# A change to a kernel

A Trainium2 kernel in raw Bass. Each change is traced through the code before it is run; then its result is given, and at the end why.

## The inputs

The reference program's inputs, by name, type and shape:

~~~text
x: float32 [8, 512, 256]
ctx_1024: float32 [8, 512, 256]
mask_Bx1xS2_bf1: bool [8, 1, 512]
L0_xattn_Wk: float32 [256, 256]
L0_xattn_bk: float32 [256]
L0_xattn_Wv: float32 [256, 256]
L0_xattn_bv: float32 [256]
L0_xattn_Wq: float32 [256, 256]
L0_xattn_bq: float32 [256]
L0_xattn_Wo: float32 [256, 256]
L0_xattn_bo: float32 [256]
L0_ffn_ln1_g: float32 [256]
L0_ffn_ln1_b: float32 [256]
L0_ffn_ln2_g: float32 [256]
L0_ffn_ln2_b: float32 [256]
L0_ffn_w_qkv: float32 [256, 768]
L0_ffn_w_o: float32 [256, 256]
L0_ffn_w_gate: float32 [256, 8]
L0_ffn_w1: float32 [8, 256, 1024]
L0_ffn_b1: float32 [8, 1024]
L0_ffn_w2: float32 [8, 1024, 256]
L0_ffn_b2: float32 [8, 256]
L1_xattn_Wq: float32 [256, 256]
L1_xattn_bq: float32 [256]
L1_xattn_Wk: float32 [256, 256]
L1_xattn_bk: float32 [256]
L1_xattn_Wv: float32 [256, 256]
L1_xattn_bv: float32 [256]
L1_ffn_w_gate: int32 [768, 256]
L1_ffn_w_up: int32 [768, 256]
L1_ffn_w_down: int32 [256, 768]
~~~

## The kernel

This version passes the check below. Parts that the changes do not touch are left out, as marked.

~~~python
import numpy as np
import concourse.bass as bass
from concourse import mybir
from contextlib import ExitStack
F32 = mybir.dt.float32
BF16 = mybir.dt.bfloat16
I32 = mybir.dt.int32
U8 = mybir.dt.uint8
U32 = mybir.dt.uint32
F16 = mybir.dt.float16
ALU = mybir.AluOpType
ACT = mybir.ActivationFunctionType
AX = mybir.AxisListType
ds = bass.ds
P = 128
B, S, D = 8, 512, 256
TT = S // P
DC = D // P
H, HD = 16, 16
HP = 32
GH = 4
NG = H // GH
G_ALL = B * NG
EPS = 1e-5
NEG = -1e30
E_N, FF = 8, 1024
FC = FF // P
NT = B * TT
TE = 256
CHOSEN = 2
XSCALE = 16.0
TILES = CHOSEN * B * S // TE + E_N - 1
WSCALE = 64.0
# ... lines 34 to 37 left out
    def __init__(self, eng, sem):
        self.eng, self.sem, self.n = eng, sem, 0
# ... lines 40 to 46 left out
class Ctx:
    def __init__(self, nc, tag, stack):
        self.nc, self.tag, self.stack, self.sems = nc, tag, stack, []
    def sb(self, name, shape, dt=F32):
        return self.stack.enter_context(self.nc.sbuf_tensor(f"{self.tag}_{name}", shape, dt))
    def ps(self, name, shape, dt=F32):
        return self.stack.enter_context(self.nc.psum_tensor(f"{self.tag}_{name}", shape, dt))
    def sem(self, name):
        self.sems.append(self.stack.enter_context(self.nc.semaphore(f"{self.tag}_{name}")))
        return self.sems[-1]
# ... lines 57 to 59 left out
MC = 60000.0
NSC = 1024.0
PRODUCTS = ((0, 0), (0, 1), (1, 0))
LOW, HIGH = 1, 0
def v_at(b, t, h):
    return ((b * TT + t) * H + h) * HC
def v_view(vall):
    return vall[:, 0:B * TT * VROW].rearrange("p (b t h c) -> p b (t h) c", b=B, t=TT, h=H)
def identity(pool, tile, set_done, count):
    pool.memset(tile[:], 0.0).then_inc(set_done, 1)
    pool.wait_ge(set_done, count)
    pool.affine_select(out=tile[:], in_=tile[:], compare_op=ALU.not_equal, fill=1.0, base=0,
                       pattern=[[-1, P]], channel_multiplier=1).then_inc(set_done, 1)
# ... lines 73 to 88 left out
def transposes(pe, psT, src, ident):
    for t in range(TT):
        for d in range(DC):
# ... lines 92 to 98 stand in the diff
    yT = c.sb("yT", [P, 2, DC, S], F16)
    pk = [c.sb(f"pk{p}", [P, 2, 2, DC, S], F16) for p in range(2)]
    wf, w16 = c.sb("wf", [P, DC, 3, D]), c.sb("w16", [P, 2, DC, 3, D], F16)
    bk, bq, bv = c.sb("bk", [P, DC]), c.sb("bq", [P, DC]), c.sb("bv", [P, 2, D])
# ... lines 103 to 109 stand in the diff
    const_in, w_in, m_in, m_out = c.sem("const_in"), c.sem("w_in"), c.sem("m_in"), c.sem("m_out")
    x_in, c_in, qk_out = ([c.sem(f"{n}{p}") for p in range(2)] for n in ("x_in", "c_in", "qk_out"))
    (set_done, m_ready, wh_ready, wl_ready, bias_ready, ch_ready, ctx_ready, x_read, var_ready, va_ready, rstd_ready,
     y_ready, t_ps, yh_ready, yT_ready, k_ps, kh_ready, kl_ready, q_ps, qh_ready, ql_ready, v_ps, v_free) = (
        c.sem(n) for n in ("set_done", "m_ready", "wh_ready", "wl_ready", "bias_ready", "ch_ready", "ctx_ready",
# ... lines 115 to 120 stand in the diff
            def load(n):
                if n >= 2:
                    sp.wait_ge(y_ready, n - 1)
                sp.dma_start(xin[n % 2][:], scr["x_src"][n].rearrange("(t p) d -> p t d", p=P)
                             ).then_inc(x_in[n % 2], 16)
                if n >= 2:
                    sp.wait_ge(ctx_ready, n - 1)
                sp.dma_start(cin[n % 2][:], scr["c_src"][n].rearrange("(c p) s -> p c s", p=P)
                             ).then_inc(c_in[n % 2], 16)
# ... lines 130 to 132 left out
            for tile, src in ((bk[:], w["bk"]), (bq[:], w["bq"]), (bv[:, 0, :], w["bv"]), (bv[:, 1, :], w["bv"])):
                sp.dma_start(tile, src).then_inc(const_in, 16)
            sp.dma_start(m8[:], w["mask"]).then_inc(m_in, 16)
            load(1)
            sp.wait_ge(m_ready, 1)
            sp.dma_start(scr["mask"], row[:]).then_inc(m_out, 16)
            for n in range(B):
                if n + 2 < B:
                    load(n + 2)
                for k, ready in ((KK, kl_ready), (QQ, ql_ready)):
# ... lines 143 to 159 stand in the diff
                if n >= 2:
                    pool.wait_ge(t_ps, n - 1)
# ... lines 162 to 227 left out
        def _(act):
            def context_high(n):
# ... lines 230 to 232 left out
                act.copy(ctx[n % 2][:, HIGH], cin[n % 2][:]).then_inc(ch_ready, 1)
            act.wait_ge(w_in, 48)
            for d in range(DC):
                act.mul(w16[:, HIGH, d], wf[:, d], WS16).then_inc(wh_ready, 1)
            context_high(0)
            act.wait_ge(bias_ready, 2)
            for n in range(B):
                par = n % 2
                if n >= 2:
                    act.wait_ge(qk_out[par], 32 * (n // 2))
# ... lines 243 to 249 left out
                act.mul(yT[:, HIGH].rearrange("p c s -> p (c s)"), psT[:], YS4).then_inc(yh_ready, 1)
                if n + 1 < B:
                    context_high(n + 1)
                for u in range(DC):
                    act.wait_ge(q_ps, n * DC + u + 1)
                    act.activation(pk[par][:, QQ, HIGH, u, :], psQ[u][:], ACT.Identity, bias=bq[:, u:u + 1]
                                   ).then_inc(qh_ready, 1)
# ... lines 257 to 263 stand in the diff
                for u in range(DC):
                    if n > 0:
                        pe.wait_ge(kl_ready, (n - 1) * DC + u + 1)
                    wide(pe, psK[u][:], w16, KK, u, ctx[par]).then_inc(k_ps, 1)
# ... lines 268 to 270 left out
                transposes(pe, psT, y[par], ident[:]).then_inc(t_ps, 1)
# ... lines 272 to 277 left out
                for u in range(DC):
# ... lines 279 to 285 stand in the diff
    pk = [c.sb(f"pk{p}", [P, 2, 2, DC, S], F16) for p in range(2)]
# ... lines 287 to 289 left out
    bk, bq, bv = c.sb("bk", [P, DC]), c.sb("bq", [P, DC]), c.sb("bv", [P, 2, D])
# ... lines 291 to 297 stand in the diff
    x_in, x_out, qk_out = ([c.sem(f"{n}{p}") for p in range(2)] for n in ("x_in", "x_out", "qk_out"))
    (set_done, g_ready, wh_ready, wl_ready, bias_ps, bias_ready, xb_ready, o_ready, xo_ready, x_read, var_ready,
     va_ready, rstd_ready, y_ready, y1_ready, t_ps, t_free, yh_ready, yT_ready, k_ps, kh_ready, kl_ready, q_ps,
     qh_ready, ql_ready, v_ps, v_free) = (
        c.sem(n) for n in ("set_done", "g_ready", "wh_ready", "wl_ready", "bias_ps", "bias_ready", "xb_ready",
# ... lines 303 to 310 left out
    with nc.Block() as block:
        @block.sync
        def _(sp):
            def load(n):
                if n >= 2:
                    sp.wait_ge(xo_ready, 2 * (n - 1))
                sp.dma_start(xin[n % 2][:], scr["x_src"][n].rearrange("(t p) d -> p t d", p=P)
                             ).then_inc(x_in[n % 2], 16)
# ... lines 319 to 326 left out
            for n in range(B):
# ... lines 328 to 330 left out
                for tile, dst in ((xo, scr["x_dst"]), (y1, scr["y_dst"])):
                    sp.dma_start(dst[n].rearrange("(t p) d -> p t d", p=P), tile[n % 2][:]).then_inc(x_out[n % 2], 16)
                for k, ready in ((KK, kl_ready), (QQ, ql_ready)):
# ... lines 334 to 347 stand in the diff
                pool.wait_ge(x_in[n % 2], 16 * (n // 2 + 1))
                pool.tensor_tensor(xin[n % 2][:], xin[n % 2][:], bo[:].unsqueeze(1).to_broadcast([P, TT, D]), ALU.add
# ... lines 350 to 352 left out
            for n in range(B):
# ... lines 354 to 360 left out
                for k, tile, ready in ((1, y, y_ready), (0, y1, y1_ready)):
# ... lines 362 to 365 left out
                                                  rstd[:, k, t:t + 1], ALU.subtract, ALU.mult)
# ... lines 367 to 372 stand in the diff
                par = n % 2
# ... lines 374 to 437 left out
        def _(act):
# ... lines 439 to 450 left out
            for n in range(B):
# ... lines 452 to 458 left out
                if n >= 2:
                    act.wait_ge(qk_out[par], 32 * (n // 2))
# ... lines 461 to 466 left out
        def _(pe):
            def turn(m):
                if m == 1:
                    pe.wait_ge(o_ready, 1)
                elif m >= 2:
                    pe.wait_ge(yT_ready, m - 1)
                transposes(pe, psT, oall[:, m], ident[:]).then_inc(t_ps, 1)
            def out_proj(m):
# ... lines 475 to 479 left out
                for v in range(2):
                    for t in (2 * v, 2 * v + 1):
                        for d in range(DC):
# ... lines 483 to 489 stand in the diff
                for u in range(DC):
# ... lines 491 to 501 left out
            for n in range(B):
# ... lines 503 to 505 left out
                transposes(pe, psT, y[n % 2], ident[:]).then_inc(t_ps, 1)
# ... lines 507 to 515 left out
                if n + 2 < B:
                    turn(n + 2)
                for k, psX, made, low in ((KK, psK, k_ps, kl_ready), (QQ, psQ, q_ps, ql_ready)):
                    for u in range(DC):
# ... lines 520 to 557 stand in the diff
        c.sem(n) for n in ("s_ps", "s_free", "e_ps", "p_ready", "pv_done", "part_done", "nparts_ready", "nT_ps",
                           "nrow_ready", "oT_ready", "o_ps", "rc_ready", "on_ready"))
    ZROWS = TILES * TE // G_ALL
    ZR = 3
    assert ZROWS * G_ALL == TILES * TE and ZROWS % ZR == 0
# ... lines 563 to 646 stand in the diff
                if G + 1 < G_ALL:
                    shift_rows(G + 1)
# ... lines 649 to 733 stand in the diff
                    shifted(G, j)
                    if G + LA < G_ALL:
                        score(G + LA, j)
                    if j == 1 and G > 0:
# ... lines 738 to 753 stand in the diff
                act.wait_ge(pv_done, TT * (G + 1))
                if G >= 2:
                    act.wait_ge(o_ps, G - 1)
                act.copy(oT[G % 2][:], psO[:]).then_inc(oT_ready, 1)
# ... lines 758 to 837 stand in the diff
    xres = c.sb("xres", [P, TT, D])
# ... lines 839 to 841 left out
    ident = c.sb("ident", [P, P])
# ... lines 843 to 855 left out
    const_in, set_done = c.sem("const_in"), c.sem("set_done")
    x_in, xfs_out, gate_out, ob_out = ([c.sem(f"{n}{p}") for p in range(2)] for n in (
        "x_in", "xfs_out", "gate_out", "ob_out"))
    (stats_done, agg_done, u_ps, o_ready, x_used, v_ps, v_free, var_ready, rstd_ready, y_ready, hi_ready, xfs_ready, tr_ps, yT_ready, logit_ready,
     exp_ready, gates_ready, gT_ps, gT_ready, ob_ready, pe_done, own, l_ps, l_free) = (
        c.sem(n) for n in ("stats_done", "agg_done", "u_ps", "o_ready", "x_used", "v_ps", "v_free", "var_ready", "rstd_ready", "y_ready", "hi_ready",
# ... lines 862 to 874 left out
    with nc.Block() as block:
        @block.sync
        def _(sp):
            def load(n, par):
                if not is_(n, 0, 1):
                    sp.wait_ge(x_used, n - 1)
                for tile, src in ((yin, scr["y1"]), (xin, scr["x1"])):
                    sp.dma_start(tile[par][:], src[ds(n, 1)].rearrange("o (t p) d -> p (o t) d", p=P)
                                 ).then_inc(x_in[par], 16)
# ... lines 884 to 1043 left out
            def turn(m):
                if m >= 1:
                    pe.wait_ge(o_ready, m)
                transposes(pe, psU, oall[:, m], ident[:]).then_inc(u_ps, 1)
# ... lines 1048 to 1102 left out
    first = c.sb("first", [P, NT, E_N])
    second = c.sb("second", [P, NT, E_N])
# ... lines 1105 to 1117 left out
    slot_f, slot = c.sb("slot_f", [P, CHOSEN, NT]), c.sb("slot", [P, CHOSEN, NT], U32)
    gsel = c.sb("gsel", [P, CHOSEN, NT])
    identh = c.sb("identh", [P, P], F16)
# ... lines 1121 to 1126 left out
    hb = hf[:].rearrange("p f t -> p (f t)").bitcast(F16)
# ... lines 1128 to 1137 left out
        c.sem(n) for n in ("gr_in", "set_done", "sel_ready", "cum_ps", "slot_ready", "slot_out", "xs_out",
                           "hi_done", "w_ready", "own", "x_ps", "x_ready", "h_ps", "h_free", "hl_ready",
                           "y_ps", "y_free"))
# ... lines 1141 to 1170 left out
            def load(s, q):
                e = sp.value_load(emap[0:1, ds(s, 1)], min_val=0, max_val=E_N - 1)
                if not (isinstance(s, int) and s < 2):
                    sp.wait_ge(x_ps, s - 1)
                    sp.wait_ge(h_free, (s - 1) * FC + 8)
                sp.dma_start(b1[q][:], scr["b1"][ds(e, 1)].rearrange("o p f -> p (o f)")).then_inc(xt_in[q], 16)
                sp.dma_start(xt[q][:], scr["xs"][ds(s * TE, TE)].rearrange("(h p) c -> p h c", p=P)
                             ).then_inc(xt_in[q], 16)
# ... lines 1179 to 1319 left out
            def transpose(s, q):
                pe.wait_ge(xt_in[q], (s - q) * 16 + 32)
                if not (isinstance(s, int) and s < 2):
                    pe.wait_ge(x_ready, s - 1)
                for ch in range(2 * DC):
                    for h in range(2):
                        last = pe.transpose(psX[q][:, ch * TE + h * P:ch * TE + (h + 1) * P],
                                            xt[q][:, h, ch * P:(ch + 1) * P], identh[:])
                last.then_inc(x_ps, 1)
# ... lines 1329 to 1388 left out
    identh = c.sb("identh", [P, P], F16)
# ... lines 1390 to 1402 left out
    pr = c.sb("pr", [P, TT, S])
# ... lines 1404 to 1410 left out
    top, nmax, tot, rec = (c.sb(n, [P, TT]) for n in ("top", "nmax", "tot", "rec"))
# ... lines 1412 to 1419 left out
        c.sem(n) for n in ("t_free", "exp_done", "ph_ready", "kqh_ready", "ctxh_ready", "vh_ready", "yah_ready",
                           "yfh_ready", "silu_done", "hh_ready", "wh_ready"))
    max_ready, pl_ready, kq_ready, ctx_ready, v_ready, ya_ready, yf_ready, hl_ready, w_ready = (
        c.sem(n) for n in ("max_ready", "pl_ready", "kq_ready", "ctx_ready", "v_ready", "ya_ready", "yf_ready",
                           "hl_ready", "w_ready"))
    wf_ready, vf_ready, yaf_ready, yff_ready, h_ready, b_free, x_used, yg_used, xo_ready = (
        c.sem(n) for n in ("wf_ready", "vf_ready", "yaf_ready", "yff_ready", "h_ready", "b_free", "x_used",
                           "yg_used", "xo_ready"))
    set_done, bias_ready, var_ready, rstd_ready, dve_own, pool_own = (
        c.sem(n) for n in ("set_done", "bias_ready", "var_ready", "rstd_ready", "dve_own", "pool_own"))
# ... lines 1430 to 1888 left out
            def transpose(parts, unit, ready, count):
                pe.wait_ge(ready, count)
                if not is_(unit, 0):
                    pe.wait_ge(t_free, unit)
                for r in range(2):
                    for d in range(DC):
                        for t in range(TT):
                            at = (r * DC + d) * S + t * P
                            last = pe.transpose(psT[:, at:at + P], parts[:, r, t, d * P:(d + 1) * P], identh[:])
                last.then_inc(t_ps, 1)
# ... lines 1899 to 1982 left out
def build(nc, a, out):
    def scratch(name, shape, dt=F32):
        return nc.dram_tensor(f"s_{name}", shape, dt).ap()
    qk0, qk1 = (scratch(f"qk{k}", [B, 2, 2, D, S], F16) for k in range(2))
    mask = scratch("mask", [B, S], F16)
    x1, y1, base = (scratch(n, [B, S, D]) for n in ("x1", "y1", "base"))
    xfs = scratch("xfs", [B, S, 2 * D], F16)
    gates = scratch("gates", [B, P, TT, 2, E_N])
    xs = scratch("xs", [TILES * TE, 2 * D], F16)
# ... lines 1992 to 1996 left out
    def phase(tag, run, *args):
        with ExitStack() as stack:
            c = Ctx(nc, tag, stack)
            run(nc, c, *args)
            for sem in c.sems:
                nc.sync.sem_clear(sem)
            nc.all_engine_barrier()
# ... lines 2004 to 2019 stand in the diff
              {"x1": x1, "y1": y1, "base": base, "xfs": xfs, "gates": gates}, oall)
    phase("ex", phase_experts, {"w1": a["w1"], "w2": a["w2"], "b1": a["b1"], "xfs": xfs, "gates": gates, "xs": xs,
# ... lines 2022 to 2027 left out
def kernel(**inputs):
# ... lines 2029 to 2031 left out
    order = np.array([(blk * 8 + 2 * hh + e) * HD + d
# ... lines 2033 to 2054 left out
    for name, v in arrays.items():
        feed[f"in_{name}"] = np.ascontiguousarray(v)
        args[name] = nc.dram_tensor(f"in_{name}", v.shape, mybir.dt.from_np(v.dtype), kind="ExternalInput").ap()
# ... lines 2058 to 2060 left out
~~~

## The check

Each version is built for the chip and then run in the instruction-level simulator with its race detector on. The run must end, and the outputs must be finite and agree with the reference within bounds. A version can fail by a data race, a semaphore race, a deadlock, NaN or inf, wrong values, a read of memory that it has not written, or a refusal by the build. The simulator fills memory that was never written with NaN and refuses most reads of bytes that still belong to an earlier tile.

## Change 1, to the kernel above

~~~diff
--- before.py
+++ after.py
@@ -92,7 +92,34 @@
             last = pe.transpose(psT[:, d * S + t * P:d * S + (t + 1) * P], src[:, t, d * P:(d + 1) * P], ident)
     return last
 KK, QQ, VV = 0, 1, 2
-def phase_first(nc, c, w, scr, vall):
+KROWS = 3 * HD
+EROWS = KROWS + 3
+RT = 64
+SLOTS = 4
+NHB = 2 * B
+class Heads:
+    def __init__(self, nc, stack):
+        def tile(name, shape, dt=F32):
+            return stack.enter_context(nc.sbuf_tensor(name, shape, dt))
+        self.k = [tile(f"K6_{s}", [P, GH, S], F16) for s in range(SLOTS)]
+        self.q = [tile(f"Q6_{s}", [P, GH, S], F16) for s in range(SLOTS)]
+        self.ident, self.identh = tile("ident", [P, P]), tile("identh", [P, P], F16)
+        self.idm, self.cmq, self.cmk = (tile(n, [P, 3, P], F16) for n in ("idm", "cmq", "cmk"))
+        self.in_ = [stack.enter_context(nc.semaphore(f"heads_in{s}")) for s in range(SLOTS)]
+    def load(self, sp, hb, e, qk, mask):
+        s, b, blk, at = hb % SLOTS, hb // 2, hb % 2, e * RT
+        src = qk[b].rearrange("k r (u d e h) s -> k r u e d (h s)", u=DC, e=2, h=GH)
+        for kq, tile, first, mid, second in ((KK, self.k[s], LOW, HD, HIGH), (QQ, self.q[s], HIGH, 2 * HD, LOW)):
+            for part, lo, hi in ((first, 0, mid), (second, mid, KROWS)):
+                run = src[kq, part, blk, e]
+                if hi - lo > HD:
+                    run = run.unsqueeze(0).to_broadcast([2, HD, GH * S])
+                sp.dma_start(tile[at + lo:at + hi].rearrange("p h n -> p (h n)"), run).then_inc(self.in_[s], 16)
+        if mask is not None:
+            sp.dma_start(self.k[s][at + KROWS:at + KROWS + 1, :, :],
+                         mask[b:b + 1, :].unsqueeze(1).to_broadcast([1, GH, S])).then_inc(self.in_[s], 16)
+LOADS0, LOADS1 = 10, 8
+def phase_first(nc, c, w, scr, vall, heads):
     xin, y = ([c.sb(f"{n}{p}", [P, TT, D]) for p in range(2)] for n in ("xin", "y"))
     cin = [c.sb(f"cin{p}", [P, DC, S]) for p in range(2)]
     ctx = [c.sb(f"ctx{p}", [P, 2, DC, S], F16) for p in range(2)]
@@ -103,7 +130,7 @@
     stats = [c.sb(f"stats{p}", [P, TT, 6]) for p in range(2)]
     mv = [c.sb(f"mv{p}", [P, TT, 2]) for p in range(2)]
     va, rstd, power = c.sb("va", [P, TT]), c.sb("rstd", [P, TT]), c.sb("power", [P, TT])
-    ident = c.sb("ident", [P, P])
+    ident = heads.ident
     m8, row = c.sb("m8", [B, S], U8), c.sb("row", [B, S], F16)
     psT = c.ps("psT", [P, DC * S])
     psK, psQ, psV = ([c.ps(f"{n}{k}", [P, S]) for k in range(2)] for n in ("psK", "psQ", "psV"))
@@ -115,6 +142,7 @@
                            "x_read", "var_ready", "va_ready", "rstd_ready", "y_ready", "t_ps", "yh_ready", "yT_ready",
                            "k_ps", "kh_ready", "kl_ready", "q_ps", "qh_ready", "ql_ready", "v_ps", "v_free"))
     QS, KS = WS16 * YS4, WS16
+    n_set = 7 + 2 * SLOTS
     with nc.Block() as block:
         @block.sync
         def _(sp):
@@ -143,17 +171,28 @@
                     sp.wait_ge(ready, DC * (n + 1))
                     sp.dma_start(scr["qk"][n, k].rearrange("r (u p) s -> p r u s", p=P), pk[n % 2][:, k]
                                  ).then_inc(qk_out[n % 2], 16)
+                if n >= B - SLOTS:
+                    hb = n - (B - SLOTS)
+                    sp.wait_ge(qk_out[hb // 2], 32)
+                    sp.wait_ge(m_out, 16)
+                    sp.wait_ge(set_done, n_set)
+                    for e in range(2):
+                        heads.load(sp, hb, e, scr["qk"], scr["mask"])
             for p in range(2):
                 sp.wait_ge(qk_out[p], 32 * (B // 2))
-            sp.wait_ge(m_out, 16)
         @block.gpsimd
         def _(pool):
-            identity(pool, ident, set_done, 1)
+            identity(pool, heads.identh, set_done, 1)
+            identity(pool, ident, set_done, 3)
             pool.memset(v_view(vall)[:, :, :, HD], 1.0).then_inc(set_done, 1)
             pool.memset(vall[:, B * TT * VROW:], 0.0).then_inc(set_done, 1)
             pool.memset(power[:], -0.5).then_inc(set_done, 1)
-            pool.wait_ge(set_done, 5)
+            for s in range(SLOTS):
+                pool.memset(heads.k[s][:], NSC).then_inc(set_done, 1)
+            pool.wait_ge(set_done, 7 + SLOTS)
             for n in range(B):
+                if n < SLOTS:
+                    pool.memset(heads.q[n][:], MC).then_inc(set_done, 1)
                 pool.wait_ge(va_ready, n + 1)
                 pool.tensor_tensor(rstd[:], va[:], power[:], ALU.pow).then_inc(rstd_ready, 1)
                 pool.wait_ge(rstd_ready, n + 1)
@@ -257,7 +296,7 @@
         @block.tensor
         def _(pe):
             pe.wait_ge(wl_ready, DC)
-            pe.wait_ge(set_done, 5)
+            pe.wait_ge(set_done, 7)
             for n in range(B):
                 par = n % 2
                 pe.wait_ge(ctx_ready, n + 1)
@@ -279,7 +318,7 @@
                     if n > 0:
                         pe.wait_ge(ql_ready, (n - 1) * DC + u + 1)
                     wide(pe, psQ[u][:], w16, QQ, u, yT).then_inc(q_ps, 1)
-def phase_second(nc, c, w, scr, vall, oall):
+def phase_second(nc, c, w, scr, vall, oall, heads):
     xin, xo, y, y1 = ([c.sb(f"{n}{p}", [P, TT, D]) for p in range(2)] for n in ("xin", "xo", "y", "y1_"))
     yT = c.sb("yT", [P, 2, DC, S], F16)
     oT = [c.sb(f"oT{p}", [P, DC, S]) for p in range(2)]
@@ -291,7 +330,7 @@
     stats = [c.sb(f"stats{p}", [P, TT, 6]) for p in range(2)]
     mv = [c.sb(f"mv{p}", [P, TT, 2]) for p in range(2)]
     va, rstd, power = c.sb("va", [P, 2, TT]), c.sb("rstd", [P, 2, TT]), c.sb("power", [P, 2, TT])
-    ident = c.sb("ident", [P, P])
+    ident = heads.ident
     psT = c.ps("psT", [P, DC * S])
     psK, psQ, psV = ([c.ps(f"{n}{k}", [P, S]) for k in range(2)] for n in ("psK", "psQ", "psV"))
     const_in, w_in, wo_in = c.sem("const_in"), c.sem("w_in"), c.sem("wo_in")
@@ -334,14 +373,18 @@
                     sp.wait_ge(ready, DC * (n + 1))
                     sp.dma_start(scr["qk"][n, k].rearrange("r (u p) s -> p r u s", p=P), pk[n % 2][:, k]
                                  ).then_inc(qk_out[n % 2], 16)
+                if n >= B - SLOTS:
+                    hb = n - (B - SLOTS)
+                    sp.wait_ge(qk_out[hb // 2], 32)
+                    sp.wait_ge(set_done, 2 + SLOTS)
+                    for e in range(2):
+                        heads.load(sp, hb, e, scr["qk"], None)
             for p in range(2):
                 sp.wait_ge(qk_out[p], 32 * (B // 2))
                 sp.wait_ge(x_out[p], 32 * (B // 2))
         @block.gpsimd
         def _(pool):
-            identity(pool, ident, set_done, 1)
             pool.memset(power[:], -0.5).then_inc(set_done, 1)
-            pool.wait_ge(set_done, 3)
             pool.wait_ge(const_in, 48)
             pool.tensor_copy(lnx[:], lnb[:].unsqueeze(2).to_broadcast([P, DC, P])).then_inc(set_done, 1)
             def residual(n):
@@ -367,6 +410,8 @@
                     last.then_inc(ready, 1)
                 if n + 2 < B:
                     residual(n + 2)
+                if n < SLOTS:
+                    pool.memset(heads.q[n][:], 0.0).then_inc(set_done, 1)
         @block.vector
         def _(dve):
             def residual(n):
@@ -483,7 +528,7 @@
                             last = pe.matmul(psV[v][:, (t % 2) * D:(t % 2 + 1) * D], oT[m % 2][:, d, t * P:(t + 1) * P],
                                              wo[:, d, :], start=d == 0, stop=d == DC - 1)
                     last.then_inc(v_ps, 1)
-            pe.wait_ge(set_done, 4)
+            pe.wait_ge(set_done, 2)
             turn(0)
             pe.wait_ge(w_in, 48)
             for k in (KK, QQ):
@@ -520,38 +565,26 @@
                         if n > 0:
                             pe.wait_ge(low, (n - 1) * DC + u + 1)
                         wide(pe, psX[u][:], w16, k, u, yT).then_inc(made, 1)
-def phase_attention(nc, c, causal, scr, vall, oall):
-    SLOTS = 4
-    NHB = 2 * B
+def phase_attention(nc, c, causal, scr, vall, oall, heads):
     LA = 2
     U = GH * TT
-    NP_BUF = 8
-    RT = 64
-    K6 = [c.sb(f"K6_{s}", [P, GH, S], F16) for s in range(SLOTS)]
-    Q6 = [c.sb(f"Q6_{s}", [P, GH, S], F16) for s in range(SLOTS)]
-    NM_BUF = 4
+    NP_BUF, NE, NM_BUF = 12, 3, 4
+    K6, Q6, ident, identh, idm, cmq, cmk = (heads.k, heads.q, heads.ident, heads.identh, heads.idm, heads.cmq,
+                                            heads.cmk)
     nm = [c.sb(f"nm{s}", [P, TT, 2, 2]) for s in range(NM_BUF)]
-    nparts = [c.sb(f"nparts{s}", [P, TT, 2, 4], F16) for s in range(2)]
+    nparts = [c.sb(f"nparts{s}", [P, TT * 2, 2, 2], F16) for s in range(2)]
     nrow = [c.sb(f"nrow{s}", [8, S], F16) for s in range(2)]
     prob = [c.sb(f"prob{s}", [P, S]) for s in range(NP_BUF)]
     oT = [c.sb(f"oT{s}", [P, S]) for s in range(2)]
-    identh, ident = c.sb("identh", [P, P], F16), c.sb("ident", [P, P])
     rc = [c.sb(f"rc{s}", [P, TT * GH]) for s in range(2)]
-    rowk, rowq = c.sb("rowk", [3, GH, S], F16), c.sb("rowq", [1, GH, S], F16)
-    if causal:
-        idm, cmq, cmk = (c.sb(n, [P, 3, P], F16) for n in ("idm", "cmq", "cmk"))
-    NS, NE = 4, 2
-    psS = c.ps("psS", [P, NS, S])
+    psS = c.ps("psS", [P, 4, S])
+    psSh = psS[:, :, :].bitcast(F16)
     psE = [c.ps(f"psE{k}", [P, S]) for k in range(NE)]
-    psO, psM = c.ps("psO", [P, S]), c.ps("psM", [P, S])
-    psMh = psM[:, :].bitcast(F16)
-    KROWS = 3 * HD
+    psO = c.ps("psO", [P, S])
     SROWS = KROWS + (0 if causal else 1)
-    EROWS = KROWS + 3
     ESC = 0.25 / (WS16 * YS4 * WS16 * (YS4 if causal else 1.0))
-    set_done, rows_set = c.sem("set_done"), c.sem("rows_set")
-    rows_in = [c.sem(f"rows_in{s}") for s in range(SLOTS)]
-    g_in = [c.sem(f"g_in{s}") for s in range(SLOTS)]
+    qk, mask = scr["qk"], scr["mask"]
+    N_LOAD, loaded_before = (LOADS1, 16 * LOADS0 * (NHB // SLOTS)) if causal else (LOADS0, 0)
     nrow_in = [c.sem(f"nrow_in{s}") for s in range(2)]
     (s_ps, s_free, e_ps, p_ready, pv_done, part_done, nparts_ready, nT_ps, nrow_ready, oT_ready, o_ps, rc_ready,
      on_ready) = (
@@ -563,84 +596,71 @@
     if causal:
         zero = c.sb("zero", [ZROWS // ZR, ZR * 2 * D], F16)
         zero_set, zero_out = c.sem("zero_set"), c.sem("zero_out")
-    N_LOAD = 8 if causal else 10
+    else:
+        mask_set = c.sem("mask_set")
     def slot(G):
         return (G // 2) % SLOTS
-    def pair_of(G, c4):
-        return (G % 2) * 2 + c4 // 2
-    def t_scores(j):
-        return TT - 1 - j // GH if causal else j // GH
-    n_set = 4 + (12 if causal else 0)
+    def pair_of(G, i):
+        return (G % 2) * 2 + i
+    def s_width(t):
+        return (t + 1) * P if causal else S
+    def e_width(t):
+        return S - t * P if causal else S
+    order = list(range(TT - 1, -1, -1)) if causal else list(range(TT))
+    pairs = []
+    for t in order:
+        pairs += [(t, i) for i in range(2)] if 2 * s_width(t) > S else [(t, None)]
+    NPAIR = len(pairs)
+    EARLY = 4
+    units = []
+    for t in range(TT):
+        n = max(1, S // e_width(t))
+        units += [(t, h, n) for h in range(0, GH, n)]
+    NU = len(units)
+    def unit_of(t, c4):
+        return next(k for k, (ut, h, n) in enumerate(units) if ut == t and h <= c4 < h + n)
+    def misc(k):
+        return ("misc", k, 0)
+    uses = []
+    for g in range(G_ALL + LA):
+        if g < G_ALL:
+            uses += [("pair", g, p) for p in range(EARLY)]
+        if g >= 1:
+            uses.append(misc(g - LA))
+        if g < G_ALL:
+            uses += [("pair", g, p) for p in range(EARLY, NPAIR)]
+    uses.append(misc(G_ALL))
+    place = {u: k for k, u in enumerate(uses)}
+    def banks(use):
+        return 2 * (place[use] % 2)
     with nc.Block() as block:
         @block.gpsimd
         def _(pool):
-            pool.memset(ident[:], 0.0).then_inc(set_done, 1)
-            pool.memset(identh[:], 0.0).then_inc(set_done, 1)
             if causal:
-                pool.memset(idm[:], 0.0).then_inc(set_done, 1)
-                pool.memset(cmq[:], 0.0).then_inc(set_done, 1)
-                pool.memset(cmk[:], 0.0).then_inc(set_done, 1)
                 pool.memset(zero[:], 0.0).then_inc(zero_set, 1)
-            pool.wait_ge(set_done, 5 if causal else 2)
-            for tile in (ident, identh):
-                pool.affine_select(out=tile[:], in_=tile[:], compare_op=ALU.not_equal, fill=1.0, base=0,
-                                   pattern=[[-1, P]], channel_multiplier=1).then_inc(set_done, 1)
-            if causal:
-                for v in range(3):
-                    at = (v - 1) * RT
-                    pool.affine_select(out=idm[:, v, :], in_=idm[:, v, :], compare_op=ALU.not_equal, fill=MC, base=at,
-                                       pattern=[[-1, P]], channel_multiplier=1).then_inc(set_done, 1)
-                    pool.affine_select(out=cmq[:, v, :], in_=cmq[:, v, :], compare_op=ALU.is_ge, fill=-MC, base=at,
-                                       pattern=[[-1, P]], channel_multiplier=1).then_inc(set_done, 1)
-                    pool.affine_select(out=cmk[:, v, :], in_=cmk[:, v, :], compare_op=ALU.is_ge, fill=-MC, base=-at,
-                                       pattern=[[1, P]], channel_multiplier=-1).then_inc(set_done, 1)
+                return
+            pool.memset(idm[:], 0.0).then_inc(mask_set, 1)
+            pool.memset(cmq[:], 0.0).then_inc(mask_set, 1)
+            pool.memset(cmk[:], 0.0).then_inc(mask_set, 1)
+            pool.wait_ge(mask_set, 3)
+            for v in range(3):
+                at = (v - 1) * RT
+                pool.affine_select(out=idm[:, v, :], in_=idm[:, v, :], compare_op=ALU.not_equal, fill=MC, base=at,
+                                   pattern=[[-1, P]], channel_multiplier=1)
+                pool.affine_select(out=cmq[:, v, :], in_=cmq[:, v, :], compare_op=ALU.is_ge, fill=-MC, base=at,
+                                   pattern=[[-1, P]], channel_multiplier=1)
+                pool.affine_select(out=cmk[:, v, :], in_=cmk[:, v, :], compare_op=ALU.is_ge, fill=-MC, base=-at,
+                                   pattern=[[1, P]], channel_multiplier=-1)
         @block.sync
         def _(sp):
-            def load(hb):
-                s, b, blk = hb % SLOTS, hb // 2, hb % 2
-                if hb >= SLOTS:
-                    sp.wait_ge(p_ready, (2 * (hb - SLOTS) + 2) * U)
-                src = scr["qk"][b].rearrange("k r (u d e h) s -> k r u e d (h s)", u=DC, e=2, h=GH)
-                for e in range(2):
-                    at = e * RT
-                    for kq, tile, first, n_first, second in ((KK, K6[s], LOW, 1, HIGH), (QQ, Q6[s], HIGH, 2, LOW)):
-                        mid = at + n_first * HD
-                        end = at + KROWS
-                        for part, lo, hi in ((first, at, mid), (second, mid, end)):
-                            m = (hi - lo) // HD
-                            dst = tile[lo:hi].rearrange("p h n -> p (h n)")
-                            run = src[kq, part, blk, e]
-                            if m > 1:
-                                run = run.unsqueeze(0).to_broadcast([m, HD, GH * S])
-                            sp.dma_start(dst, run).then_inc(g_in[s], 16)
-                    if not causal:
-                        sp.dma_start(K6[s][at + KROWS:at + KROWS + 1, :, :],
-                                     scr["mask"][b:b + 1, :].unsqueeze(1).to_broadcast([1, GH, S])
-                                     ).then_inc(g_in[s], 16)
             def shift_rows(G):
                 s, p0 = slot(G), (G % 2) * 2
                 sp.wait_ge(nrow_ready, G + 1)
-                for x in range(2):
-                    for r in range(2):
-                        at = (1 - x) * RT + KROWS + 1 + r
-                        row = r * 4 + x * 2
-                        sp.dma_start(Q6[s][at:at + 1, p0:p0 + 2, :], nrow[G % 2][row:row + 2, :]
-                                     ).then_inc(nrow_in[G % 2], 16)
-            load(0)
-            sp.wait_ge(rows_set, 2)
-            for s in range(SLOTS):
                 for e in range(2):
-                    at = e * RT + KROWS
-                    if causal:
-                        sp.dma_start(K6[s][at:at + 3], rowk[:]).then_inc(rows_in[s], 16)
-                    else:
-                        sp.dma_start(K6[s][at + 1:at + 3], rowk[1:3]).then_inc(rows_in[s], 16)
-                    sp.dma_start(Q6[s][at:at + 1], rowq[:]).then_inc(rows_in[s], 16)
-                if s == 0:
-                    load(1)
+                    at = e * RT + KROWS + 1
+                    sp.dma_start(Q6[s][at:at + 2, p0:p0 + 2, :], nrow[G % 2][4 * e:4 * e + 4, :]
+                                 ).then_inc(nrow_in[G % 2], 16)
             shift_rows(0)
-            load(2)
-            load(3)
             if causal:
                 sp.wait_ge(zero_set, 1)
             for G in range(G_ALL):
@@ -649,85 +669,93 @@
                 if causal:
                     sp.dma_start(scr["xs"][G * ZROWS:(G + 1) * ZROWS].rearrange("(p r) c -> p (r c)", r=ZR), zero[:]
                                  ).then_inc(zero_out, 16)
-                if G % 2 == 0 and G >= 2 and G // 2 + SLOTS - 1 < NHB:
-                    load(G // 2 + SLOTS - 1)
+                if G >= 2 and G // 2 + SLOTS - 1 < NHB:
+                    if G % 2 == 0:
+                        sp.wait_ge(p_ready, G * NU)
+                    heads.load(sp, G // 2 + SLOTS - 1, G % 2, qk, mask)
             if causal:
                 sp.wait_ge(zero_out, 16 * G_ALL)
         @block.tensor
         def _(pe):
+            def banks_free(use):
+                if place[use] < 2:
+                    return
+                kind, g, p = uses[place[use] - 2]
+                if kind == "pair":
+                    pe.wait_ge(s_free, g * NPAIR + p + 1)
+                    return
+                if g >= 1:
+                    pe.wait_ge(on_ready, g)
+                if g + 1 < G_ALL:
+                    pe.wait_ge(nrow_ready, g + 2)
             def score(G, j):
-                i = G * U + j
-                t, c4 = t_scores(j), 2 * (j % GH // 2) + 1 - j % 2
-                e = c4 % 2
-                s, pr, at = slot(G), pair_of(G, c4), e * RT
-                n = (t + 1) * P if causal else S
-                if i >= NS:
-                    pe.wait_ge(s_free, i // 2 * 2 + 2 - NS)
-                last = pe.matmul(psS[:, i % NS, 0:n], Q6[s][at:at + SROWS, pr, t * P:(t + 1) * P],
+                t, i, e = order[j // GH], j % GH // 2, 1 - j % 2
+                p = next(k for k, (pt, pi) in enumerate(pairs) if pt == t and pi in (i, None))
+                n, first = s_width(t), j % 2 == 0 and (i == 0 or pairs[p][1] is not None)
+                use, s, pr, at = ("pair", G, p), slot(G), pair_of(G, i), e * RT
+                if first:
+                    banks_free(use)
+                bank, col = banks(use) + e, i * n if pairs[p][1] is None else 0
+                last = pe.matmul(psS[:, bank, col:col + n], Q6[s][at:at + SROWS, pr, t * P:(t + 1) * P],
                                  K6[s][at:at + SROWS, pr, 0:n], start=True, stop=not causal)
                 if causal:
                     for u in range(2):
-                        last = pe.matmul(psS[:, i % NS, t * P:n], idm[at:at + RT, u + 1 - e, :],
-                                         cmq[at:at + RT, u + 1 - e, :],
-                                         start=False, stop=u == 1)
+                        last = pe.matmul(psS[:, bank, col + t * P:col + n], idm[at:at + RT, u + 1 - e, :],
+                                         cmq[at:at + RT, u + 1 - e, :], start=False, stop=u == 1)
                 last.then_inc(s_ps, 1)
             def shifted(G, j):
-                i = G * U + j
-                t, c4 = j // GH, j % GH
-                e = c4 % 2
-                s, pr, at = slot(G), pair_of(G, c4), e * RT
-                q0 = t * P if causal else 0
-                if i >= NE:
-                    pe.wait_ge(p_ready, i + 1 - NE)
-                last = pe.matmul(psE[i % NE][:, 0:S - q0], K6[s][at:at + EROWS, pr, t * P:(t + 1) * P],
-                                 Q6[s][at:at + EROWS, pr, q0:S], start=True, stop=not causal)
+                t, c4, e = j // GH, j % GH, j % 2
+                s, pr, at, w = slot(G), pair_of(G, c4 // 2), e * RT, e_width(t)
+                k = unit_of(t, c4)
+                unit, col = G * NU + k, (c4 - units[k][1]) * w
+                if col == 0 and unit >= NE:
+                    pe.wait_ge(p_ready, unit + 1 - NE)
+                last = pe.matmul(psE[unit % NE][:, col:col + w], K6[s][at:at + EROWS, pr, t * P:(t + 1) * P],
+                                 Q6[s][at:at + EROWS, pr, S - w:S], start=True, stop=not causal)
                 if causal:
                     for u in range(2):
-                        last = pe.matmul(psE[i % NE][:, 0:P], idm[at:at + RT, u + 1 - e, :],
-                                         cmk[at:at + RT, u + 1 - e, :],
-                                         start=False, stop=u == 1)
+                        last = pe.matmul(psE[unit % NE][:, col:col + P], idm[at:at + RT, u + 1 - e, :],
+                                         cmk[at:at + RT, u + 1 - e, :], start=False, stop=u == 1)
                 last.then_inc(e_ps, 1)
             def weigh(G, t):
-                q0 = t * P if causal else 0
+                w = e_width(t)
                 if t == 0:
                     pe.wait_ge(oT_ready, G)
-                pe.wait_ge(p_ready, G * U + (t + 1) * GH)
+                pe.wait_ge(p_ready, G * NU + unit_of(t, GH - 1) + 1)
                 for c4 in range(GH):
-                    at = v_at(G // NG, t, (G % NG) * GH + c4)
-                    last = pe.matmul(psO[c4 * HP:(c4 + 1) * HP, q0:S], vall[:, at:at + HP],
-                                     prob[(t * GH + c4) % NP_BUF][:, 0:S - q0], start=t == 0, stop=t == TT - 1)
+                    k = unit_of(t, c4)
+                    at, col = v_at(G // NG, t, (G % NG) * GH + c4), (c4 - units[k][1]) * w
+                    last = pe.matmul(psO[c4 * HP:(c4 + 1) * HP, S - w:S], vall[:, at:at + HP],
+                                     prob[(G * NU + k) % NP_BUF][:, col:col + w], start=t == 0, stop=t == TT - 1)
                 last.then_inc(pv_done, 1)
-            def maxima(G):
-                pe.wait_ge(nparts_ready, G + 1)
-                if G in (1, 2):
-                    pe.wait_ge(nrow_ready, G)
-                elif G >= 3:
-                    pe.wait_ge(on_ready, G - 2)
-                for t in range(TT):
-                    last = pe.transpose(psMh[0:8, t * P:(t + 1) * P],
-                                        nparts[G % 2][:, t].rearrange("p r y -> p (r y)"), identh[:])
-                last.then_inc(nT_ps, 1)
-            def turn(G):
-                pe.wait_ge(oT_ready, G + 1)
-                pe.wait_ge(nrow_ready, min(G + 3, G_ALL))
-                if G >= G_ALL - 2:
-                    pe.wait_ge(on_ready, G)
-                for t in range(TT):
-                    last = pe.transpose(psM[:, t * P:(t + 1) * P], oT[G % 2][:, t * P:(t + 1) * P], ident[:])
-                last.then_inc(o_ps, 1)
+            def turn(k):
+                use = misc(k)
+                banks_free(use)
+                if k + 1 < G_ALL:
+                    G = k + 1
+                    pe.wait_ge(nparts_ready, G + 1)
+                    for t in range(TT):
+                        last = pe.transpose(psSh[0:8, banks(use) + 1, t * P:(t + 1) * P],
+                                            nparts[G % 2][:, 2 * t:2 * t + 2].rearrange("p x r i -> p (x r i)"),
+                                            identh[:])
+                    last.then_inc(nT_ps, 1)
+                if k >= 1:
+                    G = k - 1
+                    pe.wait_ge(oT_ready, G + 1)
+                    for t in range(TT):
+                        last = pe.transpose(psS[:, banks(use), t * P:(t + 1) * P], oT[G % 2][:, t * P:(t + 1) * P],
+                                            ident[:])
+                    last.then_inc(o_ps, 1)
             def loaded(G):
-                s = slot(G)
-                pe.wait_ge(g_in[s], 16 * N_LOAD * (G // 2 // SLOTS + 1))
-                pe.wait_ge(rows_in[s], 64)
-            pe.wait_ge(set_done, n_set)
-            loaded(0)
+                pe.wait_ge(heads.in_[slot(G)], loaded_before + 16 * N_LOAD * (G // 2 // SLOTS + 1))
             for G in range(LA):
+                loaded(G)
                 for j in range(U):
                     score(G, j)
-                    if G == 1 and j == 5:
-                        maxima(0)
+                    if G == 1 and j == 7:
+                        turn(-1)
             for G in range(G_ALL):
-                pe.wait_ge(nrow_in[G % 2], 64 * (G // 2 + 1))
+                pe.wait_ge(nrow_in[G % 2], 32 * (G // 2 + 1))
                 if G + LA < G_ALL:
                     loaded(G + LA)
                 for j in range(U):
@@ -738,16 +766,14 @@
                         weigh(G - 1, TT - 1)
                     elif j == 5:
                         weigh(G, 0)
-                        if G + 1 < G_ALL:
-                            maxima(G + 1)
+                    elif j == 7:
+                        turn(G)
                     elif j == 9:
                         weigh(G, 1)
-                        if G > 0:
-                            turn(G - 1)
                     elif j == 13:
                         weigh(G, 2)
             weigh(G_ALL - 1, TT - 1)
-            turn(G_ALL - 1)
+            turn(G_ALL)
         @block.scalar
         def _(act):
             def evacuate(G):
@@ -758,80 +784,75 @@
             def shift_rows(G):
                 act.wait_ge(nT_ps, G + 1)
                 if G >= 2:
-                    act.wait_ge(nrow_in[G % 2], 64 * (G // 2))
-                act.copy(nrow[G % 2][:], psMh[0:8, 0:S]).then_inc(nrow_ready, 1)
+                    act.wait_ge(nrow_in[G % 2], 32 * (G // 2))
+                act.copy(nrow[G % 2][:], psSh[0:8, banks(misc(G - 1)) + 1, 0:S]).then_inc(nrow_ready, 1)
             shift_rows(0)
             for G in range(G_ALL):
-                for j in range(U):
-                    i = G * U + j
-                    t = j // GH
-                    n = S - t * P if causal else S
-                    act.wait_ge(e_ps, i + 1)
-                    if i >= NP_BUF:
-                        act.wait_ge(pv_done, i // GH - 1)
-                    act.activation(prob[j % NP_BUF][:, 0:n], psE[i % NE][:, 0:n], ACT.Exp, scale=ESC
+                for k, (t, h, n) in enumerate(units):
+                    unit, w = G * NU + k, n * e_width(t)
+                    if k == 8 and G + 1 < G_ALL:
+                        shift_rows(G + 1)
+                    act.wait_ge(e_ps, G * U + t * GH + h + n)
+                    if unit >= NP_BUF:
+                        g, old = divmod(unit - NP_BUF, NU)
+                        act.wait_ge(pv_done, TT * g + units[old][0] + 1)
+                    act.activation(prob[unit % NP_BUF][:, 0:w], psE[unit % NE][:, 0:w], ACT.Exp, scale=ESC
                                    ).then_inc(p_ready, 1)
-                    if j == 2 and G > 0:
+                    if k == 2 and G > 0:
                         evacuate(G - 1)
-                    if j == 7 and G + 1 < G_ALL:
-                        shift_rows(G + 1)
             evacuate(G_ALL - 1)
         @block.vector
         def _(dve):
-            dve.memset(rowk[:], NSC).then_inc(rows_set, 1)
-            dve.memset(rowq[:], 0.0 if causal else MC)
-            dve.wait_ge(rows_set, 1)
-            dve.memset(rowk[0:1], 0.0).then_inc(rows_set, 1)
-            def top(G, m):
-                i = G * U + 2 * m
-                t = t_scores(2 * m)
-                n = (t + 1) * P if causal else S
-                if m == 0 and G >= NM_BUF:
+            def top(G, p):
+                t, i = pairs[p]
+                at, n = banks(("pair", G, p)), s_width(t)
+                if p == 0 and G >= NM_BUF:
                     dve.wait_ge(nparts_ready, G - NM_BUF + 1)
-                dve.wait_ge(s_ps, i + 2)
-                dve.tensor_reduce(nm[G % NM_BUF][:, t, :, m % 2], psS[:, i % NS:i % NS + 2, 0:n], axis=AX.X,
-                                  op=ALU.max, negate=True).then_inc(s_free, 2)
+                dve.wait_ge(s_ps, G * U + order.index(t) * GH + (GH if i is None else 2 * i + 2))
+                if i is None:
+                    dve.tensor_reduce(nm[G % NM_BUF][:, t], psS[:, at:at + 2, 0:2 * n]
+                                      .rearrange("p x (i n) -> p x i n", i=2), axis=AX.X, op=ALU.max,
+                                      negate=True).then_inc(s_free, 1)
+                else:
+                    dve.tensor_reduce(nm[G % NM_BUF][:, t, :, i], psS[:, at:at + 2, 0:n], axis=AX.X, op=ALU.max,
+                                      negate=True).then_inc(s_free, 1)
             def shift(G, k):
-                src = nm[G % NM_BUF][:].rearrange("p t x i -> p t (x i)")
+                src = nm[G % NM_BUF][:].rearrange("p t x i -> p (t x) i")
                 dst = nparts[G % 2]
                 if k == 0:
-                    dve.wait_ge(s_free, (G + 1) * U)
+                    dve.wait_ge(s_free, (G + 1) * NPAIR)
                     if G >= 2:
                         dve.wait_ge(nT_ps, G - 1)
                     dve.tensor_scalar(dst[:, :, HIGH], src, 1.0 / NSC, None, ALU.mult).then_inc(part_done, 1)
                 else:
                     dve.wait_ge(part_done, G + 1)
-                    dve.scalar_tensor_tensor(out=dst[:, :, LOW], in0=src, scalar=1.0 / NSC,
-                                             in1=dst[:, :, HIGH],
+                    dve.scalar_tensor_tensor(out=dst[:, :, LOW], in0=src, scalar=1.0 / NSC, in1=dst[:, :, HIGH],
                                              op0=ALU.mult, op1=ALU.subtract).then_inc(nparts_ready, 1)
-            def normalise(G, k):
-                den = psM[:].rearrange("p (m c) -> p m c", c=HP)
-                if k == 0:
-                    dve.wait_ge(o_ps, G + 1)
-                    dve.reciprocal(rc[G % 2][:], den[:, :, HD]).then_inc(rc_ready, 1)
-                else:
-                    dve.wait_ge(rc_ready, G + 1)
-                    g = G % NG
-                    dve.tensor_tensor(oall[:, G // NG, :, g * GH * HD:(g + 1) * GH * HD]
-                                      .rearrange("p t (c d) -> p t c d", c=GH),
-                                      den[:, :, 0:HD].rearrange("p (t c) d -> p t c d", c=GH),
-                                      rc[G % 2][:].rearrange("p (t c) -> p t c", c=GH).unsqueeze(3)
-                                      .to_broadcast([P, TT, GH, HD]), ALU.mult).then_inc(on_ready, 1)
+            def normalise(G):
+                den = psS[:, banks(misc(G + 1)), :].rearrange("p (m c) -> p m c", c=HP)
+                g = G % NG
+                dve.wait_ge(o_ps, G + 1)
+                dve.reciprocal(rc[G % 2][:], den[:, :, HD]).then_inc(rc_ready, 1)
+                dve.wait_ge(rc_ready, G + 1)
+                dve.tensor_tensor(oall[:, G // NG, :, g * GH * HD:(g + 1) * GH * HD]
+                                  .rearrange("p t (c d) -> p t c d", c=GH),
+                                  den[:, :, 0:HD].rearrange("p (t c) d -> p t c d", c=GH),
+                                  rc[G % 2][:].rearrange("p (t c) -> p t c", c=GH).unsqueeze(3)
+                                  .to_broadcast([P, TT, GH, HD]), ALU.mult).then_inc(on_ready, 1)
             for G in range(LA):
-                for m in range(U // 2):
-                    top(G, m)
-                    if G == 1 and m < 2:
-                        shift(0, m)
+                for p in range(NPAIR):
+                    top(G, p)
+                    if G == 1 and p < 2:
+                        shift(0, p)
             for G in range(G_ALL):
-                for m in range(U // 2):
+                for p in range(NPAIR):
                     if G + LA < G_ALL:
-                        top(G + LA, m)
-                    if m < 2 and G + 1 < G_ALL:
-                        shift(G + 1, m)
-                    if m in (5, 6) and G > 0:
-                        normalise(G - 1, m - 5)
-            normalise(G_ALL - 1, 0)
-            normalise(G_ALL - 1, 1)
+                        top(G + LA, p)
+                    if p < 2 and G + 1 < G_ALL:
+                        shift(G + 1, p)
+                    if p == EARLY - 1 and G > 0:
+                        normalise(G - 1)
+            normalise(G_ALL - 1)
 def phase_gates(nc, c, w, scr, oall):
     xin, yin, y, base, ob = ([c.sb(f"{n}{p}", [P, TT, D]) for p in range(2)] for n in ("xin", "yin", "y", "base", "ob"))
     oT = [c.sb(f"oT{p}", [P, DC, S]) for p in range(2)]
@@ -2004,16 +2025,17 @@
     with ExitStack() as kept:
         vall = kept.enter_context(nc.sbuf_tensor("vall", [P, B * TT * VROW + HP], F32))
         oall = kept.enter_context(nc.sbuf_tensor("oall", [P, B, TT, D], F32))
+        heads = Heads(nc, kept)
         phase("t0", phase_first,
               {"wk": chunks(a["wk0"]), "wq": chunks(a["wq0"]), "wv": chunks(a["wv0"]), "bk": a["bk0"], "bq": a["bq0"],
                "bv": a["bv0"].partition_broadcast(P), "mask": a["mask"]},
-              {"x_src": a["x"], "c_src": a["ctxT"], "qk": qk0, "mask": mask}, vall)
-        phase("a0", phase_attention, False, {"qk": qk0, "mask": mask}, vall, oall)
+              {"x_src": a["x"], "c_src": a["ctxT"], "qk": qk0, "mask": mask}, vall, heads)
+        phase("a0", phase_attention, False, {"qk": qk0, "mask": mask}, vall, oall, heads)
         phase("t1", phase_second,
               {"wk": chunks(a["wk1"]), "wq": chunks(a["wq1"]), "wv": chunks(a["wv1"]), "wo": chunks(a["wo0"]),
                "bo": a["bo0"].partition_broadcast(P), "lng": a["g1"], "lnb": a["be1"]},
-              {"x_src": a["x"], "x_dst": x1, "y_dst": y1, "qk": qk1}, vall, oall)
-        phase("a1", phase_attention, True, {"qk": qk1, "xs": xs}, vall, oall)
+              {"x_src": a["x"], "x_dst": x1, "y_dst": y1, "qk": qk1}, vall, oall, heads)
+        phase("a1", phase_attention, True, {"qk": qk1, "mask": None, "xs": xs}, vall, oall, heads)
         phase("t2", phase_gates,
               {"wo": chunks(a["wo1"]), "lng": a["g2"].partition_broadcast(P), "lnb": a["be2"].partition_broadcast(P),
                "wg": chunks(a["wg"]), "b2": a["b2"]},
~~~

### Trace

1. Hunks in order.
- `Heads` holds K/Q tiles (4 slots each), identities, causal masks and `heads_in{s}`, all kept across phases. Its `load` issues the DMAs.
- t0: `ident` is shared; `m_out` wait moves; `set_done` grows to 15; K is memset to `NSC`, Q to `MC`; slots 0-3 preload when n >= 4.
- t1: `identity` and a pool wait are removed; the PE waits for 2; Q is memset to 0; preload added.
- Attention: `psS` 4 banks, `psE` 3, `psO` 1, `psM` gone; `uses` alternates bank pairs; causal tiles are packed into units; `nparts`, `nrow`, 12 `prob` buffers and the waits are rewritten.
- `build` passes `heads`.

2. t0 `set_done`. `identh` gives 1, 2 and `ident` 3, 4; the three memsets reach 7, K reaches 11, Q in n = 0..3 reaches 15. `n_set = 7 + 2 * SLOTS` = 15. The second identity waits for 3, its own memset. All increments come from the pool. The PE's 7 covers `ident`, `vall` and `power`.

3. Can `sp.wait_ge(qk_out[hb // 2], 32)` be met by later batches' increments? At n = 4, hb 0 reads batch 0 while DMAs of batches 0, 2 and 4 share `qk_out[0]`. The scalar engine runs `act.wait_ge(qk_out[par], 32 * (n // 2))` before writing `pk` at n = 2. That is 32 when only batch 0 has incremented, and batch 2's store follows its result. So batch 0 had landed before batch 2 was issued. hb 2 and 3 use `qk_out[1]` for batch 1 likewise. The Trainium skill's DMA page warns of two in-flight DMAs filling one count; this chain excludes it. t1 prints the same wait.

4. Load counts. Each half has 2 K and 2 Q DMAs, plus the mask in a0: 10 per hb in a0, 8 in a1. Four hb per slot give 640, which is `loaded_before`. Slot 0 in a0 expects 160; its next load, hb 4, is issued at G = 2 after `p_ready` reaches 2*NU, hence after the PE passed 160. The last load is hb 15 at G = 24, 25; a1 then expects 768 for its first.

5. Rows. K row 48 is the mask, 49-50 stay 1024. Q row 48 is `MC` in a0, and t1 rewrites all of Q to zero before loading rows 0-47. Does the stale mask row harm a1? It is finite and multiplies zero; causal scores use 48 rows anyway. Rows above 50 are not used by the matmuls on K and Q.

6. t1 removals. `power` gives 1, `lnx` 2, the Q memsets 6 = `2 + SLOTS`. `pool.wait_ge(set_done, 3)` guarded `power` against the pool's own later read. Is it now unguarded? The PE waits for 2 before `turn(0)`; the residual and its variance need the PE's output projection, and the pool needs that variance before `rstd`. The dependency returns through another engine. The inner rstd lines are omitted, but both ends agree with the printed semaphores. The sync wait for 6 at n = 4 needs only pool iteration 3, whose `residual(5)` input was queued earlier.

7. Masks. `idm`, `cmq`, `cmk` are selected in a0 without increments and read by the PE in a1. Between stand the end of a0, `all_engine_barrier`, and all of t1, where later pool work is waited on. In a0 the in-place selects follow `mask_set` 3 and touch separate `v` slices.

8. Bank rotation. Plain NPAIR = 8. Causal widths 512, 384, 256, 128 give 2+2+1+1 = 6. `uses` begins pairs of group 0, pairs 0-3 of group 1, misc(-1), the rest; the PE issues `turn(-1)` at j = 7, after pair 3. Main G issues group G+2 with `turn(G)` at j = 7, matching misc(G). The tail is misc(30), misc(31), misc(32), matching too. `banks_free` waits on the use two places back: `s_free` for a pair, `on_ready` and `nrow_ready` for a misc. misc(32) waits for 30 and 32, both reachable. Within misc, the scalar engine reads bank +1 and the vector engine bank +0, so neither meets the PE's other writes.

9. Packed banks. Causal t = 1 writes columns 0:256, then 256:512, with `start=True` each. Does the second start spoil the first? The Trainium skill's PSUM page says it clears bits, not data, and the first group has finished. The same holds for two or four groups in `psE`. The mask matmuls add to columns just written.

10. Order and indices. Bank +e makes `x` equal `e`; the transposed row is `x*4 + r*2 + i`, so `nrow[4 * e:4 * e + 4]` fills two Q rows by two pairs in order. The DMA sides are [4,512] and [2,2,512], equal counts; the earlier code already used [2,512] against [1,2,512]. Two DMAs give 32 per group, as waited. The 4-D reduction writes `[x, i]`, the shape of `nm[:, t]`.

11. Deadlock trial at middle G. The vector engine runs tops 0-3, shifting group G+1, then `normalise(G-1)` waits `o_ps` G. `turn(G)` needs `s_free` for pair 2, `nparts_ready` G+2 and `oT_ready` G; the last comes after scalar unit 2, fed by `weigh(G-1,3)` at j = 1. Pair 5 (j = 10 plain, 12 causal) waits for the scalar shift before unit 8, whose `nT_ps` was issued at j = 7. The chain moves.

12. Buffers. Causal NU = 4+4+2+1 = 11. Unit u reuses the `prob` tile of u-12: plain k = 12 needs `weigh(G,0)` at j = 5; k = 8 needs `weigh(G-1,3)` at j = 1; causal k = 10 needs t = 2 of G-1. `psE` waits `unit + 1 - NE` at column 0. Shift rows for group 31 reuse the place of group 23, covered by the wait at G = 24. PSUM totals exactly 8 banks; heads add about 35 KiB of SBUF, while row and ident tiles leave the phases.

13. No printed line yields a fault. The riskiest new access is the preload's DRAM read through `qk_out`, closed by the scalar engine's wait before reusing `pk`. Residual risk sits in cross-phase selects without increments and in omitted `set_done` waits. The forecast is a pass.

Verdict before the run: it passes the check (chance of passing: 82 in 100).

### Result

The version failed with a data race.

~~~text
PsumBankConflict: PSUM bank conflict (core 0): PE WRITE(a1_psE2) and the earlier PE WRITE(a1_psE2) both use PSUM bank 6, partitions 0-31, and nothing orders them: the earlier instruction is PE instruction #2985 and engine PE is only synchronized with PE instructions through #2978. PSUM collision: two Tensor Engine matmuls from different row tiles (stationary operands at SBUF partitions 0 and 64, tiling mode 64x128) write the same PSUM bank quadrant (partitions 0-127 and 0-127) without ordering. The PE array runs different row tiles of one tiling mode concurrently; on trn2 this is NRT error 1004 (PSUM_COLLISION) at 4 or more fp32 columns per matmul and silently wrong sums at 1-2 columns.
Prior Instruction I-8820 :  PE Matmult out=[dt.float32@a1_psE2_set:[[512, 128], [1, 128]]] in=[dt.float16@cmk_set+256:[[384, 64], [1, 128]], dt.float16@idm_set+256:[[384, 64], [1, 128]]] start_tensor_calc=False stop_tensor_calc=True tile_size=(64, 128) tile_position=(0, 0)  update:S[a1_e_ps]++1
Current Instruction I-8825 :  PE Matmult out=[dt.float32@a1_psE2_set+256:[[512, 128], [1, 256]]] in=[dt.float16@Q6_0_set+131328:[[2048, 51], [1, 256]], dt.float16@K6_0_set+131328:[[2048, 51], [1, 128]]] start_tensor_calc=True stop_tensor_calc=False tile_size=(64, 128) tile_position=(64, 0) 
~~~

## Trying a fix

The message names two PE matmuls into `a1_psE2`, bank 6. The earlier is a mask matmul at tile position (0, 0), the current a K/Q matmul at (64, 0), column 256. Causal t = 2 has width 256, so `n = max(1, S // e_width(t))` packs two heads into one bank; t = 3 packs four. Consecutive heads alternate `e`, hence row tiles 0 and 64. `shifted` waits only at `col == 0`, so the next head can overlap the previous one. The change's packing removed the separate banks; step 9 treated only written-bits. A repair that leaves both row tiles in one bank needs completion ordering between its heads. Before head j, `e_ps` must reach `G * U + j`, which counts exactly its predecessors. Waiting there keeps the packing. Packed `score` needs none: bank `+ e` keeps one row tile per bank.

~~~diff
--- before.py
+++ after.py
@@ -711,4 +711,6 @@
                 if col == 0 and unit >= NE:
                     pe.wait_ge(p_ready, unit + 1 - NE)
+                elif col > 0:
+                    pe.wait_ge(e_ps, G * U + j)
                 last = pe.matmul(psE[unit % NE][:, col:col + w], K6[s][at:at + EROWS, pr, t * P:(t + 1) * P],
                                  Q6[s][at:at + EROWS, pr, S - w:S], start=True, stop=not causal)
~~~

The new wait covers the last mask matmul of the preceding head, for both t = 2 and t = 3. Every increment it counts belongs to a PE matmul already issued, so it cannot deadlock; later `e_ps` increments follow the wait. No tile or count changes. Bank reuse remains guarded by `p_ready`. The plain phase has only unpacked units. The main risk is a later causal fault that the early stop hid, such as a value or buffer error. Chance of passing: 87 in 100.

The patched version passed the check.

The pass confirms that waiting for the preceding head's completion removes the conflict in the packed units for t = 2 and t = 3, and the check found no second fault behind it; the patched version was not run on a chip. The patch cures the fault. Heads alternate in `e`, so each added wait is needed. It gives up overlap between neighbouring heads of a unit and keeps the packing.

## Why change 1 failed

The Trainium skill's PSUM page states the rule: different row tiles may not access one bank at the same time, and disjoint columns do not help. It agrees with the message on the error, so a chip would be harmed. Before the change `psE[i % NE]` held one head, and `pe.wait_ge(p_ready, i + 1 - NE)` preceded every reuse of a bank.

The trace in hindsight. Step 9 went wrong. It asked of packed banks only "Does the second start spoil the first?" and added "The same holds for two or four groups in `psE`". Its "the first group has finished", carried over from `psS` to `psE`, assumed that issue on one engine orders two matmuls into one bank even from different row tiles; `at = e * RT` was never set beside the heads of a unit. Step 12 recorded that `psE` waits at column 0 without asking what guards the later columns. Step 13's "No printed line yields a fault" is therefore false: the lines of `shifted` that make the fault are printed in the diff.

Step 10's "Bank +e" held the contrast: score packing puts heads of one `e` together in `psS`, while `psE` packing mixes both.

Step 9's statement on flags is sound but answers another hazard. The causal count of 11 units and the exact 8 banks in step 12 recount correctly, and the patched version keeps both.

To carry over. When a change packs several matmul outputs into one PSUM bank, list each writer's start partition in SBUF: outputs from different row tiles of one tiling mode in the same bank quadrant need a wait or an explicit drain between them even at disjoint columns, and sharing the TensorE queue is neither.
